# Cleanup of the macaron kernel: build-truncation parameter, a bf16 scratch constant and a per-pass constant taken out

A Trainium2 kernel in raw Bass, reviewed for correctness before it was run.

## The reference

~~~python
import numpy as np
import jax
import jax.numpy as jnp
def _softmax(x, axis=-1):
    return jax.nn.softmax(x, axis=axis)
def _gelu(x):
    return jax.nn.gelu(x, approximate=True)
def _silu(x):
    return jax.nn.silu(x)
def _sigmoid(x):
    return jax.nn.sigmoid(x)
def _layernorm(x, axis=-1, eps=1e-05):
    m = jnp.mean(x, axis=axis, keepdims=True)
    v = jnp.var(x, axis=axis, keepdims=True)
    return (x - m) / jnp.sqrt(v + eps)
def _scatter_add(tgt, idx, src, axis=0):
    return tgt.at[idx].add(src)
def _segment_sum(src, seg, n):
    return jax.ops.segment_sum(src, seg, n)
kernel_name = 'mk_macaron_d2_jaxref_r8_820016'
def setup_inputs(seed: int=0):
    np.random.seed(seed)
    _w = jnp.asarray
    def _L0_attn_setup():
        import jax, jax.numpy as jnp
        import numpy as np
        B, S, E, H = (2, 256, 128, 8)
        DH = E // H
        F = DH // 2
        key = jax.random.key(seed)
        ks = jax.random.split(key, 7)
        sc = E ** (-0.5)
        return {'x': jax.random.normal(ks[0], (B, S, E), dtype=jnp.float32), 'Wq': jax.random.normal(ks[1], (E, E), dtype=jnp.float32) * sc, 'Wk': jax.random.normal(ks[2], (E, E), dtype=jnp.float32) * sc, 'Wv': jax.random.normal(ks[3], (E, E), dtype=jnp.float32) * sc, 'norm_w': jnp.ones((H, DH), dtype=jnp.float32), 'Wo': jax.random.normal(ks[4], (E, E), dtype=jnp.float32) * sc, 'bo': jnp.zeros((E,), dtype=jnp.float32), 'diff_weight': jnp.float32(0.2)}
    _L0_attn_in = _L0_attn_setup()
    def _L0_ffn_setup():
        import jax, jax.numpy as jnp
        import numpy as np
        DIM = 128
        DEPTH = 6
        HEADS = 16
        DIM_HEAD = 64
        WINDOW = 32
        INNER = HEADS * DIM_HEAD
        DIM_INNER = int(DIM * 4 * 2 / 3)
        QK_SCALE = 8.0
        def shift_tokens(t):
            a, s = jnp.split(t, 2, -1)
            s = jnp.pad(s, ((0, 0), (1, 0), (0, 0)))[:, :-1]
            return jnp.concatenate([a, s], -1)
        def l2norm(t):
            return t / jnp.maximum(jnp.linalg.norm(t, axis=-1, keepdims=True), 1e-12)
        def rotate_half(x):
            x1, x2 = jnp.split(x, 2, -1)
            return jnp.concatenate([-x2, x1], -1)
        def rotary_tables(n):
            half = jnp.arange(0, DIM_HEAD, 2, dtype=jnp.float32)
            inv_freq = 1.0 / 10000.0 ** (half / DIM_HEAD)
            t = jnp.arange(n, dtype=jnp.float32)
            freqs = t[:, None] * inv_freq[None, :]
            freqs = jnp.concatenate([freqs, freqs], -1)
            base_scale = (half + 0.4 * DIM_HEAD) / (1.4 * DIM_HEAD)
            power = (t - n // 2) / (WINDOW // 2)
            scale = base_scale[None, :] ** power[:, None]
            scale = jnp.concatenate([scale, scale], -1)
            return (freqs, scale)
        def local_attention(q, k, v):
            b, h, n, d = q.shape
            w = WINDOW
            nw = n // w
            bq = q.reshape(b, h, nw, w, d)
            bk = k.reshape(b, h, nw, w, d)
            bv = v.reshape(b, h, nw, w, d)
            def look(t):
                p = jnp.pad(t, ((0, 0), (0, 0), (1, 0), (0, 0), (0, 0)))
                return jnp.concatenate([p[:, :, :nw], p[:, :, 1:]], axis=3)
            bk2, bv2 = (look(bk), look(bv))
            seq = jnp.arange(n).reshape(nw, w)
            seq_p = jnp.pad(seq, ((1, 0), (0, 0)), constant_values=-1)
            jt = jnp.concatenate([seq_p[:nw], seq_p[1:]], axis=1)
            it = seq[:, :, None]
            jb = jt[:, None, :]
            mask = (it < jb) | (it > jb + w) | (jb == -1)
            sim = jnp.einsum('bhwie,bhwje->bhwij', bq, bk2) * QK_SCALE
            sim = jnp.where(mask, -jnp.finfo(sim.dtype).max, sim)
            attn = jax.nn.softmax(sim, -1)
            out = jnp.einsum('bhwij,bhwje->bhwie', attn, bv2)
            return out.reshape(b, h, n, d)
        def attn_layer(x, Wqkv, qs, ksc, Wo):
            b, n, _ = x.shape
            qkv = x @ Wqkv
            q, k, v = jnp.split(qkv, 3, -1)
            sh = lambda t: t.reshape(b, n, HEADS, DIM_HEAD).transpose(0, 2, 1, 3)
            q, k, v = (sh(q), sh(k), sh(v))
            q = l2norm(q) * qs
            k = l2norm(k) * ksc
            freqs, scale = rotary_tables(n)
            cos, sin = (jnp.cos(freqs), jnp.sin(freqs))
            q = q * cos * scale + rotate_half(q) * sin * scale
            inv = 1.0 / scale
            k = k * cos * inv + rotate_half(k) * sin * inv
            out = local_attention(q, k, v)
            out = out.transpose(0, 2, 1, 3).reshape(b, n, INNER)
            return out @ Wo
        def ffn_layer(x, g, bln, W1, b1, W2, b2):
            mu = x.mean(-1, keepdims=True)
            var = ((x - mu) ** 2).mean(-1, keepdims=True)
            xn = (x - mu) / jnp.sqrt(var + 1e-05) * g + bln
            hg = xn @ W1 + b1
            a, gate = jnp.split(hg, 2, -1)
            return a * jax.nn.gelu(gate, approximate=False) @ W2 + b2
        key = jax.random.key(seed)
        ks = jax.random.split(key, 8)
        B, N = (2, 256)
        init = lambda k, shape: jax.random.normal(k, shape, jnp.float32) * 0.02
        return {'x': jax.random.normal(ks[0], (B, N, DIM), jnp.float32), 'Wqkv': init(ks[1], (DEPTH, DIM, 3 * INNER)), 'q_scale': jnp.ones((DEPTH, DIM_HEAD), jnp.float32), 'k_scale': jnp.ones((DEPTH, DIM_HEAD), jnp.float32), 'Wo': init(ks[2], (DEPTH, INNER, DIM)), 'ln_g': jnp.ones((DEPTH, DIM), jnp.float32), 'ln_b': jnp.zeros((DEPTH, DIM), jnp.float32), 'W1': init(ks[3], (DEPTH, DIM, 2 * DIM_INNER)), 'b1': jnp.zeros((DEPTH, 2 * DIM_INNER), jnp.float32), 'W2': init(ks[4], (DEPTH, DIM_INNER, DIM)), 'b2': jnp.zeros((DEPTH, DIM), jnp.float32)}
    _L0_ffn_in = _L0_ffn_setup()
    def _L1_attn_setup():
        import jax, jax.numpy as jnp
        import numpy as np
        B, T, E, H = (4, 256, 128, 16)
        S = E // H
        key = jax.random.key(seed)
        ks = jax.random.split(key, 4)
        x = jax.random.normal(ks[0], (B, T, E), dtype=jnp.float32)
        Wk = jax.random.normal(ks[1], (E, E), dtype=jnp.float32) * E ** (-0.5)
        Wq = jax.random.normal(ks[2], (E, E), dtype=jnp.float32) * E ** (-0.5)
        Wo = jax.random.normal(ks[3], (E, E), dtype=jnp.float32) * E ** (-0.5)
        bo = jnp.zeros((E,), dtype=jnp.float32)
        return {'x': x, 'Wk': Wk, 'Wq': Wq, 'Wo': Wo, 'bo': bo}
    _L1_attn_in = _L1_attn_setup()
    def _L1_ffn_setup():
        import jax, jax.numpy as jnp
        import numpy as np
        DIM = 128
        HIDDEN = 384
        SCALE = 1.0 / 127.0
        def _dequant(w_int, dtype):
            return w_int.astype(dtype) * jnp.asarray(SCALE, dtype)
        key = jax.random.key(seed)
        k_x, k_g, k_u, k_d = jax.random.split(key, 4)
        x = jax.random.normal(k_x, (4, 256, DIM), dtype=jnp.float32)
        w_gate = jax.random.randint(k_g, (HIDDEN, DIM), -127, 128, dtype=jnp.int32)
        w_up = jax.random.randint(k_u, (HIDDEN, DIM), -127, 128, dtype=jnp.int32)
        w_down = jax.random.randint(k_d, (DIM, HIDDEN), -127, 128, dtype=jnp.int32)
        return {'x': x, 'w_gate': w_gate, 'w_up': w_up, 'w_down': w_down}
    _L1_ffn_in = _L1_ffn_setup()
    _d = {'L0_attn_x': _L0_attn_in['x'], 'L0_attn_Wq': _L0_attn_in['Wq'], 'L0_attn_Wk': _L0_attn_in['Wk'], 'L0_attn_Wv': _L0_attn_in['Wv'], 'L0_attn_norm_w': _L0_attn_in['norm_w'], 'L0_attn_Wo': _L0_attn_in['Wo'], 'L0_attn_bo': _L0_attn_in['bo'], 'L0_attn_diff_weight': _L0_attn_in['diff_weight'], 'L0_ffn_Wqkv': _L0_ffn_in['Wqkv'], 'L0_ffn_q_scale': _L0_ffn_in['q_scale'], 'L0_ffn_k_scale': _L0_ffn_in['k_scale'], 'L0_ffn_Wo': _L0_ffn_in['Wo'], 'L0_ffn_ln_g': _L0_ffn_in['ln_g'], 'L0_ffn_ln_b': _L0_ffn_in['ln_b'], 'L0_ffn_W1': _L0_ffn_in['W1'], 'L0_ffn_b1': _L0_ffn_in['b1'], 'L0_ffn_W2': _L0_ffn_in['W2'], 'L0_ffn_b2': _L0_ffn_in['b2'], 'L1_attn_Wk': _L1_attn_in['Wk'], 'L1_attn_Wq': _L1_attn_in['Wq'], 'L1_attn_Wo': _L1_attn_in['Wo'], 'L1_attn_bo': _L1_attn_in['bo'], 'L1_ffn_w_gate': _L1_ffn_in['w_gate'], 'L1_ffn_w_up': _L1_ffn_in['w_up'], 'L1_ffn_w_down': _L1_ffn_in['w_down']}
    _x0 = _d['L0_attn_x']
    _d['L0_attn_x'] = jax.random.normal(jax.random.fold_in(jax.random.key(seed), 1), (8, 256, 128), dtype=_x0.dtype)
    del _x0
    return _d
def reference(L0_attn_x, L0_attn_Wq, L0_attn_Wk, L0_attn_Wv, L0_attn_norm_w, L0_attn_Wo, L0_attn_bo, L0_attn_diff_weight, L0_ffn_Wqkv, L0_ffn_q_scale, L0_ffn_k_scale, L0_ffn_Wo, L0_ffn_ln_g, L0_ffn_ln_b, L0_ffn_W1, L0_ffn_b1, L0_ffn_W2, L0_ffn_b2, L1_attn_Wk, L1_attn_Wq, L1_attn_Wo, L1_attn_bo, L1_ffn_w_gate, L1_ffn_w_up, L1_ffn_w_down):
    def _L0_attn_ref(x, Wq, Wk, Wv, norm_w, Wo, bo, diff_weight):
        import jax, jax.numpy as jnp
        import numpy as np
        B, S, E, H = (2, 256, 128, 8)
        DH = E // H
        F = DH // 2
        b, s, e = x.shape
        qs = (x @ Wq.T).reshape(b, s, H, 2, F)
        ks_ = (x @ Wk.T).reshape(b, s, H, 2, F)
        vs = (x @ Wv.T).reshape(b, s, H, DH)
        scale = F ** (-0.5)
        scores = jnp.einsum('bqhif,bkhif->ibhqk', qs, ks_) * scale
        atts = jax.nn.softmax(scores, axis=-1)
        att = atts[0] - diff_weight * atts[1]
        o = jnp.einsum('bhqk,bkhe->bqhe', att, vs)
        eps = jnp.finfo(o.dtype).eps
        rms = jax.lax.rsqrt(jnp.mean(o * o, axis=(-2, -1), keepdims=True) + eps)
        normed = (o * rms * norm_w).reshape(b, s, e)
        return (normed @ Wo.T + bo) * (1.0 - diff_weight)
    def _L0_ffn_ref(x, Wqkv, q_scale, k_scale, Wo, ln_g, ln_b, W1, b1, W2, b2):
        import jax, jax.numpy as jnp
        import numpy as np
        DIM = 128
        DEPTH = 6
        HEADS = 16
        DIM_HEAD = 64
        WINDOW = 32
        INNER = HEADS * DIM_HEAD
        DIM_INNER = int(DIM * 4 * 2 / 3)
        QK_SCALE = 8.0
        def shift_tokens(t):
            a, s = jnp.split(t, 2, -1)
            s = jnp.pad(s, ((0, 0), (1, 0), (0, 0)))[:, :-1]
            return jnp.concatenate([a, s], -1)
        def l2norm(t):
            return t / jnp.maximum(jnp.linalg.norm(t, axis=-1, keepdims=True), 1e-12)
        def rotate_half(x):
            x1, x2 = jnp.split(x, 2, -1)
            return jnp.concatenate([-x2, x1], -1)
        def rotary_tables(n):
            half = jnp.arange(0, DIM_HEAD, 2, dtype=jnp.float32)
            inv_freq = 1.0 / 10000.0 ** (half / DIM_HEAD)
            t = jnp.arange(n, dtype=jnp.float32)
            freqs = t[:, None] * inv_freq[None, :]
            freqs = jnp.concatenate([freqs, freqs], -1)
            base_scale = (half + 0.4 * DIM_HEAD) / (1.4 * DIM_HEAD)
            power = (t - n // 2) / (WINDOW // 2)
            scale = base_scale[None, :] ** power[:, None]
            scale = jnp.concatenate([scale, scale], -1)
            return (freqs, scale)
        def local_attention(q, k, v):
            b, h, n, d = q.shape
            w = WINDOW
            nw = n // w
            bq = q.reshape(b, h, nw, w, d)
            bk = k.reshape(b, h, nw, w, d)
            bv = v.reshape(b, h, nw, w, d)
            def look(t):
                p = jnp.pad(t, ((0, 0), (0, 0), (1, 0), (0, 0), (0, 0)))
                return jnp.concatenate([p[:, :, :nw], p[:, :, 1:]], axis=3)
            bk2, bv2 = (look(bk), look(bv))
            seq = jnp.arange(n).reshape(nw, w)
            seq_p = jnp.pad(seq, ((1, 0), (0, 0)), constant_values=-1)
            jt = jnp.concatenate([seq_p[:nw], seq_p[1:]], axis=1)
            it = seq[:, :, None]
            jb = jt[:, None, :]
            mask = (it < jb) | (it > jb + w) | (jb == -1)
            sim = jnp.einsum('bhwie,bhwje->bhwij', bq, bk2) * QK_SCALE
            sim = jnp.where(mask, -jnp.finfo(sim.dtype).max, sim)
            attn = jax.nn.softmax(sim, -1)
            out = jnp.einsum('bhwij,bhwje->bhwie', attn, bv2)
            return out.reshape(b, h, n, d)
        def attn_layer(x, Wqkv, qs, ksc, Wo):
            b, n, _ = x.shape
            qkv = x @ Wqkv
            q, k, v = jnp.split(qkv, 3, -1)
            sh = lambda t: t.reshape(b, n, HEADS, DIM_HEAD).transpose(0, 2, 1, 3)
            q, k, v = (sh(q), sh(k), sh(v))
            q = l2norm(q) * qs
            k = l2norm(k) * ksc
            freqs, scale = rotary_tables(n)
            cos, sin = (jnp.cos(freqs), jnp.sin(freqs))
            q = q * cos * scale + rotate_half(q) * sin * scale
            inv = 1.0 / scale
            k = k * cos * inv + rotate_half(k) * sin * inv
            out = local_attention(q, k, v)
            out = out.transpose(0, 2, 1, 3).reshape(b, n, INNER)
            return out @ Wo
        def ffn_layer(x, g, bln, W1, b1, W2, b2):
            mu = x.mean(-1, keepdims=True)
            var = ((x - mu) ** 2).mean(-1, keepdims=True)
            xn = (x - mu) / jnp.sqrt(var + 1e-05) * g + bln
            hg = xn @ W1 + b1
            a, gate = jnp.split(hg, 2, -1)
            return a * jax.nn.gelu(gate, approximate=False) @ W2 + b2
        for i in range(DEPTH):
            x = attn_layer(shift_tokens(x), Wqkv[i], q_scale[i], k_scale[i], Wo[i]) + x
            x = ffn_layer(shift_tokens(x), ln_g[i], ln_b[i], W1[i], b1[i], W2[i], b2[i]) + x
        return x
    def _L1_attn_ref(x, Wk, Wq, Wo, bo):
        import jax, jax.numpy as jnp
        import numpy as np
        B, T, E, H = (4, 256, 128, 16)
        S = E // H
        b, t, e = x.shape
        h, s = (H, E // H)
        scale = e ** (-0.25)
        k = (x @ Wk).reshape(b, t, h, s).transpose(0, 2, 1, 3)
        q = (x @ Wq).reshape(b, t, h, s).transpose(0, 2, 1, 3)
        v = (x @ Wk).reshape(b, t, h, s).transpose(0, 2, 1, 3)
        dot = jnp.einsum('bhqd,bhkd->bhqk', q * scale, k * scale)
        attn = jax.nn.softmax(dot, axis=-1)
        out = jnp.einsum('bhqk,bhkd->bhqd', attn, v)
        out = out.transpose(0, 2, 1, 3).reshape(b, t, e)
        return out @ Wo + bo
    def _L1_ffn_ref(x, w_gate, w_up, w_down):
        import jax, jax.numpy as jnp
        import numpy as np
        DIM = 128
        HIDDEN = 384
        SCALE = 1.0 / 127.0
        def _dequant(w_int, dtype):
            return w_int.astype(dtype) * jnp.asarray(SCALE, dtype)
        wg = _dequant(w_gate, x.dtype)
        wu = _dequant(w_up, x.dtype)
        wd = _dequant(w_down, x.dtype)
        gate = jnp.einsum('bsd,hd->bsh', x, wg)
        up = jnp.einsum('bsd,hd->bsh', x, wu)
        h = jax.nn.silu(gate) * up
        return jnp.einsum('bsh,dh->bsd', h, wd)
    x = L0_attn_x
    x = x + 0.5 * _L0_ffn_ref(_layernorm(x, axis=-1), L0_ffn_Wqkv, L0_ffn_q_scale, L0_ffn_k_scale, L0_ffn_Wo, L0_ffn_ln_g, L0_ffn_ln_b, L0_ffn_W1, L0_ffn_b1, L0_ffn_W2, L0_ffn_b2)
    x = x + _L0_attn_ref(_layernorm(x, axis=-1), L0_attn_Wq, L0_attn_Wk, L0_attn_Wv, L0_attn_norm_w, L0_attn_Wo, L0_attn_bo, L0_attn_diff_weight)
    x = x + 0.5 * _L0_ffn_ref(_layernorm(x, axis=-1), L0_ffn_Wqkv, L0_ffn_q_scale, L0_ffn_k_scale, L0_ffn_Wo, L0_ffn_ln_g, L0_ffn_ln_b, L0_ffn_W1, L0_ffn_b1, L0_ffn_W2, L0_ffn_b2)
    x = x + 0.5 * _L1_ffn_ref(_layernorm(x, axis=-1), L1_ffn_w_gate, L1_ffn_w_up, L1_ffn_w_down)
    x = x + _L1_attn_ref(_layernorm(x, axis=-1), L1_attn_Wk, L1_attn_Wq, L1_attn_Wo, L1_attn_bo)
    x = x + 0.5 * _L1_ffn_ref(_layernorm(x, axis=-1), L1_ffn_w_gate, L1_ffn_w_up, L1_ffn_w_down)
    return x
_drawn_inputs = setup_inputs
def setup_inputs(seed=0):
    import zlib
    import numpy as np
    out = dict(_drawn_inputs(seed))
    spreads = {'L0_attn_norm_w': (1.0, 0.2),
     'L0_attn_bo': (0.0, 0.1),
     'L0_ffn_q_scale': (1.0, 0.6),
     'L0_ffn_k_scale': (1.0, 0.6),
     'L0_ffn_ln_g': (1.0, 0.6),
     'L0_ffn_ln_b': (0.0, 0.8),
     'L0_ffn_b1': (0.0, 0.413),
     'L0_ffn_b2': (0.0, 0.1),
     'L1_attn_bo': (0.0, 0.8)}
    factors = {'L1_attn_Wk': 8.0, 'L1_attn_Wq': 8.0, 'L1_attn_Wo': 8.0}
    for name, (base, spread) in spreads.items():
        noise = np.random.default_rng([zlib.crc32(name.encode()), seed]).standard_normal(out[name].shape)
        drawn = base * np.exp(spread * noise) if base else spread * noise
        out[name] = jnp.asarray(drawn.astype(out[name].dtype))
    for name, factor in factors.items():
        out[name] = (out[name] * factor).astype(out[name].dtype)
    return out
~~~

## The kernel before

This version passed the check below.

Parts that the change does not touch are left out, as marked.

~~~python
import numpy as np
from contextlib import ExitStack
import concourse.bass as bass
from concourse import mybir
P = 128
GROUPS, QUADS, WINDOWS, WIN = 2, 4, 8, 32
SEQS, TOKENS = GROUPS * QUADS, WINDOWS * WIN
TILES = GROUPS * WINDOWS
BATCH = 512
BATCHES = SEQS * TOKENS // BATCH
DEPTH, HEADS, DH = 6, 16, 64
PAIRS = HEADS // 2
INNER = HEADS * DH
FF = int(P * 4 * 2 / 3)
FFC = [128, 128, FF - 256]
QK_SCALE = 8.0
HID = 384
PASSES = 2
MASKED = -1e30
def shape_constants():
    half = np.arange(0, DH, 2, dtype=np.float32)
    inv_freq = (1.0 / 10000.0 ** (half / DH)).astype(np.float32)
    t = np.arange(TOKENS, dtype=np.float32)
    freqs = t[:, None] * inv_freq[None, :]
    freqs = np.concatenate([freqs, freqs], -1).astype(np.float64)
    base = ((half + np.float32(0.4 * DH)) / np.float32(1.4 * DH)).astype(np.float64)
    power = (t.astype(np.float64) - TOKENS // 2) / (WIN // 2)
    scale = base[None, :] ** power[:, None]
    scale = np.concatenate([scale, scale], -1)
    sign = np.where(np.arange(DH) < DH // 2, -1.0, 1.0)[None, :]
    cos, sin = np.cos(freqs), np.sin(freqs) * sign
    tabs = np.stack([cos * scale, sin * scale, cos / scale, sin / scale])
    tabs = tabs.reshape(4, WINDOWS, 1, WIN, DH)
    tabs = np.broadcast_to(tabs, (4, WINDOWS, QUADS, WIN, DH))
    tabs = tabs.reshape(4, WINDOWS, P, DH).transpose(2, 0, 1, 3)
    i = np.arange(P)[:, None] % WIN
    j = np.arange(WIN)[None, :]
    own, prev = np.where(j <= i, 0.0, MASKED), np.where(j >= i, 0.0, MASKED)
    none = np.full((P, WIN), MASKED)
    mask = np.stack([np.concatenate(x, 1) for x in ([own, none], [prev, own], [own, prev])], 1)
    return (np.ascontiguousarray(tabs, np.float32), np.ascontiguousarray(mask, np.float32),
            np.eye(P, dtype=np.float32))
def macaron(nc, x, w, cst, out, stop_after=99):
    fp32, bf16, i32 = mybir.dt.float32, mybir.dt.bfloat16, mybir.dt.int32
    ALU, ACT, AX = mybir.AluOpType, mybir.ActivationFunctionType, mybir.AxisListType
    with ExitStack() as ctx:
        ctx.enter_context(nc.allow_non_contiguous_dma(reason="a layer's vectors, one element a partition"))
        def sb(name, shape, dt=fp32):
            return ctx.enter_context(nc.sbuf_tensor(name, shape, dt))
        def sem(name):
            return ctx.enter_context(nc.semaphore(name))
        X = sb("X", [P, GROUPS, WINDOWS + 1, P])
        Y = sb("Y", [P, GROUPS, WINDOWS + 1, P])
        ident = sb("ident", [P, P])
        ident_bf = sb("ident_bf", [P, P], bf16)
        ones = sb("ones", [P, P])
        mean_w = sb("mean_w", [P, P])
        mhalf = sb("mhalf", [P, 1])
        zero_bf = sb("zero_bf", [P, P], bf16)
        mask_bf = sb("mask_bf", [P, 3, DH], bf16)
        tabs = sb("tabs", [P, 4, WINDOWS, DH])
        wqkv = sb("wqkv", [P, 3 * INNER])
        wo = sb("wo", [P, PAIRS, P])
        w1 = sb("w1", [P, 2 * FF])
        w2 = sb("w2", [P, 3, P])
        b1 = sb("b1", [P, 6])
        lnp = sb("lnp", [P, 3])
        qks = sb("qks", [P, 2, DH])
        rot = sb("rot", [P, 4, WINDOWS, DH])
        xst = sb("xst", [P, 2, P])
        sq = sb("sq", [P, 2, BATCH])
        t1 = sb("t1", [P, 2, 4, BATCH])
        t2 = sb("t2", [P, 2, BATCH])
        ss = sb("ss", [P, 2, 32])
        rn = sb("rn", [P, 2, 2, 32])
        qT = sb("qT", [P, PAIRS, P])
        kT = [sb(f"kT{g}", [P, PAIRS, QUADS, 2, 2, WIN]) for g in range(2)]
        mx = sb("mx", [P, 2, HEADS])
        pr = sb("pr", [P, 2, PAIRS, 2, DH])
        sm = sb("sm", [P, 2, HEADS])
        rs = sb("rs", [P, 2, HEADS])
        pT = sb("pT", [P, PAIRS, P])
        vj = [sb(f"vj{g}", [P, QUADS, 2, BATCH]) for g in range(2)]
        osb = sb("osb", [P, PAIRS, 2, DH])
        oT = sb("oT", [P, PAIRS, 2, P])
        xs = sb("xs", [P, BATCHES, BATCH])
        vs = xs[:, :, :].rearrange("p (g a) n -> p g a n", g=2)
        cen = sb("cen", [P, BATCHES, BATCH])
        sqd = sb("sqd", [P, BATCHES, BATCH])
        ve = sb("ve", [P, TILES])
        rstd = sb("rstd", [P, TILES])
        wraw = sb("wraw", [P, 7, P])
        iraw = tabs[:, :, :, :].rearrange("p a w d -> p (a w d)")[:, 0:3 * HID].rearrange("p (m n) -> p m n", m=3).bitcast(i32)
        wi = vj[0][:, :, :, :].rearrange("p j a n -> p (j a n)")[:, 0:3 * HID].rearrange("p (m n) -> p m n", m=3)
        vec = sb("vec", [P, 8])
        t1f = t1[:, :, :, :].rearrange("p g c n -> p (g c) n")
        pe_ring = pr[:, :, :, :, :].rearrange("p g m a k -> p (g m a k)").rearrange("p (r t k) -> p r t k", r=4, k=TOKENS)
        pn_ring = t1f[:, 0:2, :].rearrange("p r (t k) -> p r t k", t=2)
        pnT = t1f[:, 2:4, :].rearrange("p r (t k) -> p r t k", t=2)
        qz = kT[0][:, :, :, :, :, :].rearrange("p m j a s k -> p (m j a s k)").rearrange("p (r a k) -> p r a k", r=4, a=4)
        kp = t1f[:, 6:8, :].rearrange("p c (r k) -> p (c r) k", k=TOKENS)
        vpad = osb[:, :, :, :].rearrange("p m a d -> p (m a d)").rearrange("p (t h d) -> p t h d", t=2, d=32)
        oTf = oT[:, :, :, :].rearrange("p m g c -> p (m g c)").rearrange("p (n k) -> p n k", k=TOKENS)
        ys, on, osq, on2, odg, ott = (oTf[:, k, :] for k in range(6))
        rotf = rot[:, :, :, :].rearrange("p a w d -> p (a w d)")
        wqp, wkp = (rotf[:, 512 * k:512 * k + 512].rearrange("p (n d) -> p n d", d=32) for k in range(2))
        wv, wot = (rotf[:, 1024 + P * k:1152 + P * k] for k in range(2))
        nm = sb("nm", [P, HEADS, 2])
        dsum = sb("dsum", [P, HEADS, 2])
        drc = sb("drc", [P, 2, HEADS, 2])
        ave = sb("ave", [P, 2])
        ars = sb("ars", [P, 2])
        gl = sq
        hh = t1[:, :, 0:3, :]
        QB = [ctx.enter_context(nc.psum_tensor(f"QB{i}", [P, BATCH], fp32)) for i in range(2)]
        TB = [ctx.enter_context(nc.psum_tensor(f"TB{i}", [P, BATCH], fp32)) for i in range(2)]
        SB = [ctx.enter_context(nc.psum_tensor(f"SB{i}", [P, BATCH], fp32)) for i in range(2)]
        OB = [ctx.enter_context(nc.psum_tensor(f"OB{i}", [P, BATCH], fp32)) for i in range(2)]
        LNB = [QB[0], QB[1], TB[0], TB[1]]
        FFB = [SB[0], SB[1], OB[0], OB[1]]
        names = """cst_ld cst_done mask_done ln_xn x_ld xt_done xt_ev
            ln_mean ln_cen ln_sqd ln_ss ln_ve ln_rs ln_dg ln_bc ln_out
            wqkv_ld wo_ld ff_ld qs_ld tab_done xst_done
            qkv_done sq_done ss_done rot_done add_done nrm_max nrm_pow qn_done kn_done v_done vj_ld0 vj_ld1
            qkt_done qkt_ev sc_done mx_done sub_done exp_done sum_done rs_done
            pt_done pt_ev pv_done on_done ot_done ot_ev y_done y_add
            xs_done h_done gelu_done hm_done f_done y_ready x_done
            raw_ld int_ld vec_done wt_done wt_ev wdup_done wi_cv wi_done wi_ev n_out
            ys_done aqk_done aqk_ev aq_ev av_done av_ev as_done am_done ae_done ac_done ad_done an_half an_done at_done at_ev apv_done
            a_on a_sq a_ss a_ve a_rs a_dg a_bc a_on2 a_y a_yt
            on_T on_ev out_st""".split()
        S = {n: sem(n) for n in names}
        def batch(b, t):
            h, g = divmod(b, 2)
            return t[:, g, 1 + 4 * h:5 + 4 * h, :].rearrange("p w c -> p (w c)")
        def natural(ap):
            return [ap[s].rearrange("(w i) e -> i w e", i=WIN) for s in range(SEQS)]
        PHASES = [("stack", 0), ("attend", 0), ("stack", 1), ("ffn", 0), ("attend", 1), ("ffn", 1)]
        X_BEFORE = [0, 4, 12, 16, 20, 28, 32]
        NORM_NO = [0, 1 + DEPTH, 2 + DEPTH, 3 + 2 * DEPTH, 4 + 2 * DEPTH, 5 + 2 * DEPTH]
        def run(stack, attention, ffn):
            for k, (kind, p) in enumerate(PHASES[:stop_after]):
                {"stack": stack, "attend": attention, "ffn": ffn}[kind](p, NORM_NO[k], X_BEFORE[k])
        X_TOTAL = X_BEFORE[min(stop_after, len(PHASES))]
        DIFF = 0
        DHS = [16, 8]
        QS = [8.0 ** -0.5, float(P) ** -0.5]
        UNITS = [8, 16]
        ROWS = 16
        def unit_ready(kind, i):
            if not 0 <= i < ROWS:
                return None
            return i if kind else (i // 2 if i % 2 else None)
        def seq_cols(t, gq, jq):
            return t[:, bass.ds(gq, 1), 1:1 + WINDOWS, bass.ds(jq * WIN, WIN)].rearrange("p g w i -> p (g w) i")
        nat = xs[:, :, :].rearrange("p b (t e) -> p (b t) e", e=P)
        def nat_tile(b, t):
            return b % 2 * WINDOWS + b // 2 * 4 + t
        block = ctx.enter_context(nc.Block())
        CREDIT = 2
        PER_PASS = DEPTH * TILES
        def tile0(p, l):
            return l * TILES + (CREDIT + p * PER_PASS)
        def layer0(p, l):
            return l + p * DEPTH
        def ln_no(p, l):
            return l + ((DEPTH + 2) * p + 1)
        @block.sync
        def _(sp):
            sp.sem_inc(S["vj_ld0"], 128)
            sp.sem_inc(S["vj_ld1"], 128)
            for k, (dst, src) in enumerate(((tabs[:, :, :, :], cst[0]), (ident[:, :], cst[2]))):
                sp.dma_start(dst, src).then_inc(S["cst_ld"], 16)
            sp.dma_start(xs[:, 3, 0:3 * DH], cst[1].rearrange("p a b -> p (a b)")).then_inc(S["cst_ld"], 16)
            sp.wait_ge(S["mask_done"], 1)
            for s, src in enumerate(natural(x)):
                g, j = divmod(s, QUADS)
                sp.dma_start(nat[32 * j:32 * j + 32, g * WINDOWS:(g + 1) * WINDOWS, :], src).then_inc(S["x_ld"], 16)
            for k, n in enumerate(("L0_attn_Wq", "L0_attn_Wk", "L0_attn_Wv", "L0_attn_Wo", "L1_attn_Wq", "L1_attn_Wk", "L1_attn_Wo")):
                sp.dma_start(wraw[:, k, :], w[n]).then_inc(S["raw_ld"], 16)
            for k, src in ((0, w["L0_attn_diff_weight"].unsqueeze(0).to_broadcast([P, 1])),
                           (3, w["L0_attn_norm_w"].rearrange("h (d o) -> (h d) o", o=1)),
                           (4, w["L0_attn_bo"].rearrange("(p o) -> p o", o=1)), (6, w["L1_attn_bo"].rearrange("(p o) -> p o", o=1))):
                sp.dma_start(vec[:, k:k + 1], src).then_inc(S["raw_ld"], 16)
            def stack(p, N0, xb):
                with sp.Fori(0, DEPTH) as l:
                    G, L = tile0(p, l), layer0(p, l)
                    sp.wait_ge(S["qkv_done"], G * 6)
                    sp.dma_start(wqkv[:, :], w["L0_ffn_Wqkv"][bass.ds(l, 1), :, :].rearrange("a p n -> p (a n)"),
                                 max_dma_last_dim=16384).then_inc(S["wqkv_ld"], 16)
                    sp.wait_ge(S["tab_done"], L * 4 + 4)
                    for k, n in enumerate(("L0_ffn_q_scale", "L0_ffn_k_scale")):
                        sp.dma_start(qks[:, k, :], w[n][bass.ds(l, 1), :].to_broadcast([P, DH])).then_inc(S["qs_ld"], 16)
                    sp.wait_ge(S["y_done"], L * WINDOWS + 1)
                    sp.dma_start(wo[:, :, :], w["L0_ffn_Wo"][bass.ds(l, 1), :, :].rearrange("a (m p) n -> p (a m) n", p=P)).then_inc(S["wo_ld"], 16)
                    sp.wait_ge(S["y_ready"], (L + (p + 1)) * BATCHES)
                    sp.dma_start(w1[:, :], w["L0_ffn_W1"][bass.ds(l, 1), :, :].rearrange("a p n -> p (a n)")).then_inc(S["ff_ld"], 16)
                    sp.dma_start(w2[:, 0:2, :], w["L0_ffn_W2"][bass.ds(l, 1), 0:256, :].rearrange("a (m p) n -> p (a m) n", p=P)).then_inc(S["ff_ld"], 16)
                    sp.dma_start(w2[0:FFC[2], 2, :], w["L0_ffn_W2"][bass.ds(l, 1), 256:FF, :].rearrange("a p n -> p (a n)")).then_inc(S["ff_ld"], 16)
                    for half in range(2):
                        o = half * FF
                        sp.dma_start(b1[:, 3 * half:3 * half + 2], w["L0_ffn_b1"][bass.ds(l, 1), o:o + 256].rearrange("a (m p) -> p (a m)", p=P)).then_inc(S["ff_ld"], 16)
                        sp.dma_start(b1[0:FFC[2], 3 * half + 2:3 * half + 3], w["L0_ffn_b1"][bass.ds(l, 1), o + 256:o + FF].rearrange("a p -> p a")).then_inc(S["ff_ld"], 16)
                    for k, n in enumerate(("L0_ffn_ln_g", "L0_ffn_ln_b", "L0_ffn_b2")):
                        sp.dma_start(lnp[:, k:k + 1], w[n][bass.ds(l, 1), :].rearrange("a p -> p a")).then_inc(S["ff_ld"], 16)
                    def spread(G, w_par, g):
                        sp.wait_ge(S["v_done"], G * 2 + 2)
                        for j in range(QUADS):
                            for h2 in range(2):
                                sp.dma_start(vj[g][64 * h2 + 32 * w_par:64 * h2 + 32 * w_par + 32, j, h2, :],
                                             vs[32 * j:32 * j + 32, g, h2, :]).then_inc(S[f"vj_ld{g}"], 16)
                    with sp.Fori(0, WINDOWS // 2) as wp:
                        for k in range(4):
                            spread(G + wp * 4 + k, k // 2, k % 2)
            run(stack, lambda *a: None, lambda *a: None)
            if stop_after > 3:
                sp.wait_ge(S["tab_done"], 4 * DEPTH * PASSES + 4)
                for k, n in enumerate(("L1_ffn_w_gate", "L1_ffn_w_up")):
                    sp.dma_start(iraw[:, k, :].rearrange("p (c d) -> p c d", d=P), w[n].rearrange("(c p) d -> p c d", p=P)).then_inc(S["int_ld"], 16)
                sp.dma_start(iraw[:, 2, :], w["L1_ffn_w_down"]).then_inc(S["int_ld"], 16)
            sp.wait_ge(S["on_ev"], 4)
            for s, dst in enumerate(natural(out)):
                g, j = divmod(s, QUADS)
                sp.dma_start(dst, nat[32 * j:32 * j + 32, g * WINDOWS:(g + 1) * WINDOWS, :]).then_inc(S["out_st"], 16)
            sp.wait_ge(S["out_st"], 16 * SEQS)
        @block.gpsimd
        def _(gp):
            gp.memset(ones[:, :], 1.0).then_inc(S["cst_done"], 1)
            gp.wait_ge(S["cst_done"], 5)
            def power(N):
                for h in range(2):
                    gp.wait_ge(S["ln_ve"], N * 2 + h + 1)
                    gp.tensor_tensor(rstd[:, 8 * h:8 * h + 8], ve[:, 8 * h:8 * h + 8], mhalf[:, 0:1].to_broadcast([P, 8]), ALU.pow).then_inc(S["ln_rs"], 1)
            def project(G, g):
                for k in range(2):
                    for c in (2 * k, 2 * k + 1):
                        gp.wait_ge(S["rot_done"], G * 8 + 2 * c + 2)
                        gp.tensor_tensor(t1[:, g, c, :], t1[:, g, c, :], t2[:, c % 2, :], ALU.add).then_inc(S["add_done"], 1)
                    gp.wait_ge(S["nrm_max"], G * 2 + k + 1)
                    if k == 0:
                        gp.wait_ge(S["qn_done"], G - 1)
                    else:
                        gp.wait_ge(S["kn_done"], G - 1)
                    gp.tensor_tensor(rn[:, g, 1, 16 * k:16 * k + 16], rn[:, g, 0, 16 * k:16 * k + 16],
                                     mhalf[:, 0:1].to_broadcast([P, 16]), ALU.pow).then_inc(S["nrm_pow"], 1)
                gp.wait_ge(S["nrm_pow"], G * 2 + 2)
                gp.wait_ge(S["add_done"], G * 4 + 4)
                t = t1[:, g, 2:4, :].rearrange("p c (h d) -> p (c h) d", d=DH)
                r = rn[:, g, 1, 16:32].unsqueeze(2).to_broadcast([P, 16, DH])
                gp.tensor_tensor(t, t, r, ALU.mult).then_inc(S["kn_done"], 1)
            gp.sem_inc(S["nrm_pow"], 2 * CREDIT)
            gp.sem_inc(S["tab_done"], 4)
            gp.sem_inc(S["a_rs"], 1)
            gp.sem_inc(S["add_done"], 4 * CREDIT)
            gp.sem_inc(S["kn_done"], CREDIT)
            def attention(kind, N0, xb):
                power(N0)
                if kind == DIFF:
                    with gp.Fori(0, SEQS) as q:
                        gp.wait_ge(S["a_ve"], q + 2)
                        gp.tensor_tensor(ars[:, :], ave[:, :], mhalf[:, 0:1].to_broadcast([P, 2]), ALU.pow).then_inc(S["a_rs"], 1)
            def ffn(q, N0, xb):
                power(N0)
            def stack(p, N0, xb):
                power(N0)
                with gp.Fori(0, DEPTH) as l:
                    G, L = tile0(p, l), layer0(p, l)
# ... lines 268 to 270 left out
                    for k in range(4):
# ... lines 272 to 274 left out
                        gp.tensor_tensor(rot[:, k, :, :].rearrange("p w (t d) -> p w t d", t=2),
                                         tabs[:, k, :, :].rearrange("p w (t d) -> p w t d", t=2),
                                         s.to_broadcast([P, WINDOWS, 2, DH // 2]), ALU.mult).then_inc(S["tab_done"], 1)
                    with gp.Fori(0, WINDOWS) as v:
                        for g in range(2):
# ... lines 280 to 283 left out
        def _(pe):
            for n, k in (("qkv_done", 6), ("qkt_done", 4), ("sc_done", 2), ("pt_done", 2), ("pv_done", 2), ("ot_done", 2)):
                pe.sem_inc(S[n], k * CREDIT)
            for n, k in (("y_done", 1), ("aqk_done", 4), ("av_done", 1), ("as_done", ROWS), ("at_done", UNITS[0]), ("apv_done", 1),
                         ("a_ss", 1), ("a_bc", 1), ("a_y", 1)):
# ... lines 289 to 389 left out
            def attend(base, L, W, n, p, parts=(True, True, True), beside=None):
                a, b, c = parts
                g = n % 2
                G = base + n
# ... lines 394 to 428 left out
            def feed_forward(p, L, N, staged):
                pe.wait_ge(S["ff_ld"], (L + 1) * 160)
                K = L * (BATCHES * 3) + CREDIT
# ... lines 432 to 459 left out
            def x_ready(xb):
                if xb == 0:
                    return lambda b: pe.wait_ge(S["xt_ev"], b + 1)
                return lambda b: pe.wait_ge(S["x_done"], xb)
            def ffn(q, N0, xb):
                if q == 0:
# ... lines 466 to 472 left out
                L = PASSES * DEPTH + q
                K = L * (BATCHES * 3) + CREDIT
# ... lines 475 to 493 left out
            def attention(kind, N0, xb):
# ... lines 495 to 507 left out
                with pe.Fori(0, SEQS) as s:
                    Q = s + (SEQS * kind + 1)
                    U = s * units + (SEQS * UNITS[0] * kind + UNITS[0])
                    pe.wait_ge(S["ys_done"], Q + 1)
                    pe.wait_ge(S["ae_done"], Q * ROWS)
                    for k, wp in enumerate((wqp, wkp)):
                        for h in range(2):
                            for r_ in range(2):
# ... lines 516 to 569 left out
            def stack(p, N0, xb):
                norm(N0, lambda b: batch(b, X), x_ready(xb))
                with pe.Fori(0, DEPTH) as l:
                    G, L, N = tile0(p, l), layer0(p, l), ln_no(p, l)
                    W = L * WINDOWS
# ... lines 575 to 589 left out
            def to_tokens():
                for b in range(BATCHES):
                    pe.wait_ge(S["x_done"], X_TOTAL)
                    for t in range(4):
                        last = pe.transpose(LNB[b][:, P * t:P * t + P], batch(b, X)[:, P * t:P * t + P], ident[:, :])
# ... lines 595 to 597 left out
        def _(act):
            act.sem_inc(S["sq_done"], 4 * CREDIT)
            act.sem_inc(S["xst_done"], 3 * CREDIT)
            act.sem_inc(S["v_done"], 2 * CREDIT)
            act.sem_inc(S["qkt_ev"], 6 * CREDIT)
            act.sem_inc(S["exp_done"], 2 * CREDIT)
            act.sem_inc(S["pt_ev"], 2 * CREDIT)
            act.sem_inc(S["ot_ev"], 2 * CREDIT)
            act.sem_inc(S["gelu_done"], CREDIT)
            for n, k in (("aqk_ev", 6), ("ae_done", ROWS), ("at_ev", UNITS[0]), ("a_sq", 1)):
                act.sem_inc(S[n], k)
# ... lines 609 to 623 left out
            def attend(base, n, w0, y_no, parts=(True, True, True), beside=None):
# ... lines 625 to 640 left out
                if beside:
                    beside()
                if a and n < TILES - 1:
                    stage(G + 1, w0 + (n + 1) // 2, 1 - g)
                if b:
# ... lines 646 to 678 left out
            def ffn(q, N0, xb):
                squares(N0)
                L = PASSES * DEPTH + q
                K = L * (BATCHES * 3) + CREDIT
# ... lines 683 to 686 left out
            def attention(kind, N0, xb):
                squares(N0)
                units = UNITS[kind]
                with act.Fori(0, SEQS) as s:
                    Q = s + (SEQS * kind + 1)
                    U = s * units + (SEQS * UNITS[0] * kind + UNITS[0])
# ... lines 693 to 721 left out
            def stack(p, N0, xb):
                squares(N0)
                with act.Fori(0, DEPTH) as l:
                    G, L, N = tile0(p, l), layer0(p, l), ln_no(p, l)
                    act.wait_ge(S["y_ready"], (L + p) * BATCHES + 2)
                    W = L * WINDOWS
                    for n in range(3):
                        attend(G, n, 0, W + (n - 2) // 2, (True, n >= 1, n >= 2))
                    with act.Fori(0, 3) as v:
                        act.wait_ge(S["y_ready"], (L + p + 1) * BATCHES)
                        for n in range(3, 7):
                            attend(G + v * 4, n, v * 2, W + v * 2 + (n - 2) // 2)
                    attend(G, 15, 0, W + 6)
                    attend(G, 16, 0, W + 7, (False, True, True))
                    attend(G, 17, 0, W + 7, (False, False, True), lambda: squares(N, (0,)))
                    K = L * (BATCHES * 3) + CREDIT
                    act.wait_ge(S["ff_ld"], (L + 1) * 160)
                    for i in range(3 * BATCHES):
                        b, c = divmod(i, 3)
                        act.wait_ge(S["h_done"], L * (BATCHES * 6) + 2 * i + 1)
                        act.wait_ge(S["hm_done"], K + (i - 2 + 1))
                        r = slice(0, FFC[c])
                        act.activation(gl[r, i % 2, :], FFB[(2 * i) % 4][r, :], ACT.Gelu, bias=b1[r, 3 + c:4 + c]).then_inc(S["gelu_done"], 1)
                        if i == 2:
                            squares(N, (1,))
            run(stack, attention, ffn)
            for b in range(BATCHES):
                act.wait_ge(S["on_T"], b + 1)
                act.activation(nat[:, nat_tile(b, 0):nat_tile(b, 4), :].rearrange("p t e -> p (t e)"), LNB[b][:, :], ACT.Copy).then_inc(S["on_ev"], 1)
        @block.vector
        def _(dve):
            dve.sem_inc(S["rot_done"], 8 * CREDIT)
            dve.sem_inc(S["ss_done"], 4 * CREDIT)
            dve.sem_inc(S["mx_done"], 2 * CREDIT)
            dve.sem_inc(S["nrm_max"], 2 * CREDIT)
            dve.sem_inc(S["qn_done"], CREDIT)
            dve.sem_inc(S["sub_done"], 2 * CREDIT)
            dve.sem_inc(S["sum_done"], CREDIT)
            dve.sem_inc(S["rs_done"], CREDIT)
            dve.sem_inc(S["on_done"], 2 * CREDIT)
            dve.sem_inc(S["hm_done"], CREDIT)
            for n, k in (("y_add", 1), ("ys_done", 1), ("aq_ev", 4), ("av_ev", 1), ("am_done", ROWS), ("ac_done", ROWS), ("ad_done", UNITS[0]),
                         ("an_half", UNITS[0]), ("an_done", UNITS[0]), ("a_on", 1), ("a_ve", 1), ("a_dg", 2), ("a_on2", 1), ("a_yt", 1)):
                dve.sem_inc(S[n], k)
            dve.wait_ge(S["cst_ld"], 48)
            dve.tensor_copy(mask_bf[:, :, :].rearrange("p a b -> p (a b)"), xs[:, 3, 0:3 * DH]).then_inc(S["mask_done"], 1)
            dve.tensor_copy(ident_bf[:, :], ident[:, :]).then_inc(S["cst_done"], 1)
            dve.memset(mean_w[:, :], 1.0 / P).then_inc(S["cst_done"], 1)
            dve.memset(mhalf[:, :], -0.5).then_inc(S["cst_done"], 1)
            dve.memset(zero_bf[:, :], 0.0)
            for g in range(2):
                dve.memset(kT[g][:, :, :, :, :, :], 0.0)
                dve.memset(vj[g][:, :, :, :], 0.0)
            dve.memset(Y[:, :, 0, :], 0.0).then_inc(S["cst_done"], 1)
            def centre(N, h, src, ready):
                for b in (2 * h, 2 * h + 1):
                    dve.wait_ge(S["ln_mean"], N * BATCHES + b + 1)
                    ready(b)
                    dve.tensor_tensor(cen[:, b, :], src(b), LNB[b][:, :], ALU.subtract).then_inc(S["ln_cen"], 1)
            def guarded(N, h):
                dve.wait_ge(S["ln_ss"], N * BATCHES + 2 * h + 2)
                dve.tensor_scalar(ve[:, 8 * h:8 * h + 8], LNB[2 * h][:, 0:8], 1e-5, None, ALU.add).then_inc(S["ln_ve"], 1)
            def diagonals(N, h):
                dve.wait_ge(S["ln_rs"], N * 2 + h + 1)
                for b in (2 * h, 2 * h + 1):
                    dve.tensor_tensor(sqd[:, b, :].rearrange("p (t k) -> p t k", k=P), ident[:, :].unsqueeze(1).to_broadcast([P, 4, P]),
                                      rstd[:, 4 * b:4 * b + 4].unsqueeze(2).to_broadcast([P, 4, P]), ALU.mult).then_inc(S["ln_dg"], 1)
            def scale(N, h, dst, done, affine=None):
                for b in (2 * h, 2 * h + 1):
                    dve.wait_ge(S["ln_bc"], N * BATCHES + b + 1)
                    dve.tensor_tensor(dst(b), cen[:, b, :], LNB[b][:, :], ALU.mult).then_inc(S["ln_xn" if affine else done], 1)
                    if affine:
                        dve.wait_ge(S["ln_xn"], affine(b))
                        dve.tensor_scalar(dst(b), dst(b), lnp[:, 0:1], lnp[:, 1:2], ALU.mult, ALU.add).then_inc(S[done], 1)
            def norm(N, src, ready, dst, done):
                for h in range(2):
                    centre(N, h, src, ready)
                for h in range(2):
                    guarded(N, h)
                for h in range(2):
                    diagonals(N, h)
                for h in range(2):
                    scale(N, h, dst, done)
            def attend(base, n, w_a, w_c, y_no, parts=(True, True, True), beside=None):
                a, b, c = parts
                g, G = n % 2, base + n
                def rotate(c4):
                    k = 2 * (c4 // 2)
                    dve.wait_ge(S["sq_done"], G * 4 + c4 + 1)
                    dve.wait_ge(S["add_done"], G * 4 + c4 - 1)
                    q = QB[c4 % 2][:, :].rearrange("p (h t d) -> p h t d", t=2, d=DH // 2)
                    cos = rot[:, k, bass.ds(w_a, 1), :]
                    sin = rot[:, k + 1, bass.ds(w_a, 1), :]
# ... lines 815 to 873 left out
            def x_ready(xb):
                if xb == 0:
                    return lambda b: dve.wait_ge(S["xt_ev"], b + 1)
                return lambda b: dve.wait_ge(S["x_done"], xb)
            def ffn(q, N0, xb):
                if q == 0:
                    dve.wait_ge(S["int_ld"], 48)
                    for m in range(3):
                        dve.tensor_scalar(wqkv[:, HID * m:HID * m + HID], iraw[:, m, :], float(np.float32(1.0 / 127.0)), None, ALU.mult).then_inc(S["wi_cv"], 1)
                    for m in range(3):
                        dve.wait_ge(S["wi_done"], m + 1)
                        dve.tensor_copy(wi[:, m, :], FFB[m][:, 0:HID]).then_inc(S["wi_ev"], 1)
                norm(N0, lambda b: batch(b, X), x_ready(xb), lambda b: cen[:, b, :], "n_out")
                L = PASSES * DEPTH + q
                K = L * (BATCHES * 3) + CREDIT
# ... lines 889 to 901 left out
            def attention(kind, N0, xb):
# ... lines 903 to 926 left out
                with dve.Fori(0, GROUPS) as gq, dve.Fori(0, QUADS) as jq:
                    s = gq * QUADS + jq
                    Q = s + (SEQS * kind + 1)
                    U = s * units + (SEQS * UNITS[0] * kind + UNITS[0])
# ... lines 931 to 989 left out
            def stack(p, N0, xb):
# ... lines 991 to 994 left out
                with dve.Fori(0, DEPTH) as l:
                    G, L, N = tile0(p, l), layer0(p, l), ln_no(p, l)
                    dve.wait_ge(S["tab_done"], L * 4 + 8)
                    dve.wait_ge(S["y_ready"], (L + p + 1) * BATCHES)
                    W = L * WINDOWS
# ... lines 1000 to 1021 left out
                    def first_scale():
                        guarded(N, 0)
                        diagonals(N, 0)
                    attend(G, 16, 0, 7, W + 7, (False, True, True), first_half)
                    centre(N, 0, lambda b: xs[:, b, :], staged)
                    attend(G, 17, 0, 7, W + 7, (False, False, True), first_scale)
                    dve.wait_ge(S["y_add"], W + (WINDOWS + 1))
                    dve.wait_ge(S["vj_ld1"], (W + (WINDOWS + 1)) * 128)
                    dve.wait_ge(S["ff_ld"], (L + 1) * 160)
                    scale(N, 0, lambda b: cen[:, b, :], "ln_out", lambda b: L * BATCHES + b + 1)
                    stage(1)
                    K = L * (BATCHES * 3) + CREDIT
                    def join(b):
                        dve.wait_ge(S["f_done"], L * BATCHES + b + 1)
                        dve.scalar_tensor_tensor(batch(b, Y), QB[b % 2][:, :], lnp[:, 2:3], batch(b, Y), ALU.add, ALU.add).then_inc(S["y_ready"], 1)
                    for i in range(3 * BATCHES):
                        b, c = divmod(i, 3)
                        dve.wait_ge(S["h_done"], L * (BATCHES * 6) + 2 * i + 2)
                        dve.wait_ge(S["gelu_done"], K + i + 1)
                        if c == 0 and b >= 2:
                            dve.wait_ge(S["f_done"], L * BATCHES + b - 1)
                        r = slice(0, FFC[c])
                        dve.scalar_tensor_tensor(hh[r, b % 2, c, :], FFB[(2 * i + 1) % 4][r, :], b1[r, c:c + 1], gl[r, i % 2, :],
                                                 ALU.add, ALU.mult).then_inc(S["hm_done"], 1)
                        if i == 2:
                            centre(N, 1, lambda b: xs[:, b, :], staged)
                        elif i == 3:
                            guarded(N, 1)
                        elif i == 5:
                            diagonals(N, 1)
                            join(0)
                            join(1)
                            scale(N, 1, lambda b: cen[:, b, :], "ln_out", lambda b: L * BATCHES + b + 1)
                    join(2)
                    join(3)
                for b in range(BATCHES):
                    dve.wait_ge(S["y_ready"], (DEPTH * (p + 1) + p) * BATCHES + b + 1)
                    dve.scalar_tensor_tensor(batch(b, X), batch(b, Y), 0.5, batch(b, X), ALU.mult, ALU.add).then_inc(S["x_done"], 1)
            run(stack, attention, ffn)
INPUTS = ["L0_attn_Wq", "L0_attn_Wk", "L0_attn_Wv", "L0_attn_norm_w", "L0_attn_Wo", "L0_attn_bo",
          "L0_attn_diff_weight", "L0_ffn_Wqkv", "L0_ffn_q_scale", "L0_ffn_k_scale", "L0_ffn_Wo", "L0_ffn_ln_g",
          "L0_ffn_ln_b", "L0_ffn_W1", "L0_ffn_b1", "L0_ffn_W2", "L0_ffn_b2", "L1_attn_Wk", "L1_attn_Wq",
          "L1_attn_Wo", "L1_attn_bo", "L1_ffn_w_gate", "L1_ffn_w_up", "L1_ffn_w_down"]
def build_program(nc, inputs, stop_after=99):
    fp32 = mybir.dt.float32
    arrays, aps = {}, {}
    for name in ["L0_attn_x"] + INPUTS:
        a = np.ascontiguousarray(inputs[name])
        if a.ndim == 0:
            a = a.reshape(1)
        arrays[name] = a
        aps[name] = nc.dram_tensor(name, a.shape, mybir.dt.from_np(a.dtype), kind="ExternalInput").ap()
    cst = []
    for name, a in zip(("rotary", "mask", "identity"), shape_constants()):
        arrays[name] = a
        cst.append(nc.dram_tensor(name, a.shape, fp32, kind="ExternalInput").ap())
    out = nc.dram_tensor("out", (SEQS, TOKENS, P), fp32, kind="ExternalOutput").ap()
    macaron(nc, aps["L0_attn_x"], aps, cst, out, stop_after)
    return arrays
def kernel(**inputs):
    import concourse.bacc as bacc
    from concourse.bass_utils import run_bass_kernel_spmd
    nc = bacc.Bacc("TRN2", target_bir_lowering=False, num_devices=1)
    arrays = build_program(nc, inputs)
    r = run_bass_kernel_spmd(nc, [arrays], core_ids=[0])
    return r.results[0]["out"]
~~~

## The change

The kernel always builds all six phases now, so the `stop_after` parameter that could truncate the program goes away in `macaron`, `build_program` and the sync block. The constant tile `zero_bf` and its memset are dropped, and `PER_PASS` is folded into `tile0`. The instruction streams of the full program should stay as they were, apart from one start-up memset, with 256 bytes per partition of SBUF given back.

~~~diff
--- before.py
+++ after.py
@@ -39,9 +39,9 @@
     none = np.full((P, WIN), MASKED)
     mask = np.stack([np.concatenate(x, 1) for x in ([own, none], [prev, own], [own, prev])], 1)
     return (np.ascontiguousarray(tabs, np.float32), np.ascontiguousarray(mask, np.float32),
             np.eye(P, dtype=np.float32))
-def macaron(nc, x, w, cst, out, stop_after=99):
+def macaron(nc, x, w, cst, out):
     fp32, bf16, i32 = mybir.dt.float32, mybir.dt.bfloat16, mybir.dt.int32
     ALU, ACT, AX = mybir.AluOpType, mybir.ActivationFunctionType, mybir.AxisListType
     with ExitStack() as ctx:
         ctx.enter_context(nc.allow_non_contiguous_dma(reason="a layer's vectors, one element a partition"))
@@ -55,9 +55,8 @@
         ident_bf = sb("ident_bf", [P, P], bf16)
         ones = sb("ones", [P, P])
         mean_w = sb("mean_w", [P, P])
         mhalf = sb("mhalf", [P, 1])
-        zero_bf = sb("zero_bf", [P, P], bf16)
         mask_bf = sb("mask_bf", [P, 3, DH], bf16)
         tabs = sb("tabs", [P, 4, WINDOWS, DH])
         wqkv = sb("wqkv", [P, 3 * INNER])
         wo = sb("wo", [P, PAIRS, P])
@@ -138,11 +137,11 @@
         PHASES = [("stack", 0), ("attend", 0), ("stack", 1), ("ffn", 0), ("attend", 1), ("ffn", 1)]
         X_BEFORE = [0, 4, 12, 16, 20, 28, 32]
         NORM_NO = [0, 1 + DEPTH, 2 + DEPTH, 3 + 2 * DEPTH, 4 + 2 * DEPTH, 5 + 2 * DEPTH]
         def run(stack, attention, ffn):
-            for k, (kind, p) in enumerate(PHASES[:stop_after]):
+            for k, (kind, p) in enumerate(PHASES):
                 {"stack": stack, "attend": attention, "ffn": ffn}[kind](p, NORM_NO[k], X_BEFORE[k])
-        X_TOTAL = X_BEFORE[min(stop_after, len(PHASES))]
+        X_TOTAL = X_BEFORE[-1]
         DIFF = 0
         DHS = [16, 8]
         QS = [8.0 ** -0.5, float(P) ** -0.5]
         UNITS = [8, 16]
@@ -157,11 +156,10 @@
         def nat_tile(b, t):
             return b % 2 * WINDOWS + b // 2 * 4 + t
         block = ctx.enter_context(nc.Block())
         CREDIT = 2
-        PER_PASS = DEPTH * TILES
         def tile0(p, l):
-            return l * TILES + (CREDIT + p * PER_PASS)
+            return l * TILES + (CREDIT + p * DEPTH * TILES)
         def layer0(p, l):
             return l + p * DEPTH
         def ln_no(p, l):
             return l + ((DEPTH + 2) * p + 1)
@@ -212,13 +210,12 @@
                     with sp.Fori(0, WINDOWS // 2) as wp:
                         for k in range(4):
                             spread(G + wp * 4 + k, k // 2, k % 2)
             run(stack, lambda *a: None, lambda *a: None)
-            if stop_after > 3:
-                sp.wait_ge(S["tab_done"], 4 * DEPTH * PASSES + 4)
-                for k, n in enumerate(("L1_ffn_w_gate", "L1_ffn_w_up")):
-                    sp.dma_start(iraw[:, k, :].rearrange("p (c d) -> p c d", d=P), w[n].rearrange("(c p) d -> p c d", p=P)).then_inc(S["int_ld"], 16)
-                sp.dma_start(iraw[:, 2, :], w["L1_ffn_w_down"]).then_inc(S["int_ld"], 16)
+            sp.wait_ge(S["tab_done"], 4 * DEPTH * PASSES + 4)
+            for k, n in enumerate(("L1_ffn_w_gate", "L1_ffn_w_up")):
+                sp.dma_start(iraw[:, k, :].rearrange("p (c d) -> p c d", d=P), w[n].rearrange("(c p) d -> p c d", p=P)).then_inc(S["int_ld"], 16)
+            sp.dma_start(iraw[:, 2, :], w["L1_ffn_w_down"]).then_inc(S["int_ld"], 16)
             sp.wait_ge(S["on_ev"], 4)
             for s, dst in enumerate(natural(out)):
                 g, j = divmod(s, QUADS)
                 sp.dma_start(dst, nat[32 * j:32 * j + 32, g * WINDOWS:(g + 1) * WINDOWS, :]).then_inc(S["out_st"], 16)
@@ -767,9 +764,8 @@
             dve.tensor_copy(mask_bf[:, :, :].rearrange("p a b -> p (a b)"), xs[:, 3, 0:3 * DH]).then_inc(S["mask_done"], 1)
             dve.tensor_copy(ident_bf[:, :], ident[:, :]).then_inc(S["cst_done"], 1)
             dve.memset(mean_w[:, :], 1.0 / P).then_inc(S["cst_done"], 1)
             dve.memset(mhalf[:, :], -0.5).then_inc(S["cst_done"], 1)
-            dve.memset(zero_bf[:, :], 0.0)
             for g in range(2):
                 dve.memset(kT[g][:, :, :, :, :, :], 0.0)
                 dve.memset(vj[g][:, :, :, :], 0.0)
             dve.memset(Y[:, :, 0, :], 0.0).then_inc(S["cst_done"], 1)
@@ -1061,9 +1057,9 @@
 INPUTS = ["L0_attn_Wq", "L0_attn_Wk", "L0_attn_Wv", "L0_attn_norm_w", "L0_attn_Wo", "L0_attn_bo",
           "L0_attn_diff_weight", "L0_ffn_Wqkv", "L0_ffn_q_scale", "L0_ffn_k_scale", "L0_ffn_Wo", "L0_ffn_ln_g",
           "L0_ffn_ln_b", "L0_ffn_W1", "L0_ffn_b1", "L0_ffn_W2", "L0_ffn_b2", "L1_attn_Wk", "L1_attn_Wq",
           "L1_attn_Wo", "L1_attn_bo", "L1_ffn_w_gate", "L1_ffn_w_up", "L1_ffn_w_down"]
-def build_program(nc, inputs, stop_after=99):
+def build_program(nc, inputs):
     fp32 = mybir.dt.float32
     arrays, aps = {}, {}
     for name in ["L0_attn_x"] + INPUTS:
         a = np.ascontiguousarray(inputs[name])
@@ -1075,9 +1071,9 @@
     for name, a in zip(("rotary", "mask", "identity"), shape_constants()):
         arrays[name] = a
         cst.append(nc.dram_tensor(name, a.shape, fp32, kind="ExternalInput").ap())
     out = nc.dram_tensor("out", (SEQS, TOKENS, P), fp32, kind="ExternalOutput").ap()
-    macaron(nc, aps["L0_attn_x"], aps, cst, out, stop_after)
+    macaron(nc, aps["L0_attn_x"], aps, cst, out)
     return arrays
 def kernel(**inputs):
     import concourse.bacc as bacc
     from concourse.bass_utils import run_bass_kernel_spmd
~~~

## The check

The check is the build for the chip, then a run in the instruction-level simulator with its race detector on. The run must end, and the outputs must be finite and agree with the reference within bounds. The ways it can end:

A. it passes
B. a data race: two accesses to the same memory (SBUF, PSUM or DRAM) that nothing orders, a PSUM bank conflict among them
C. a semaphore race: a wait that different increments can meet, or an increment or clear that is not ordered with a wait and can change what the wait sees
D. deadlock or hang: instructions wait on each other for ever, whether the build finds the cycle, the simulator stops, or the run times out
E. NaN or inf turns up in an output or on the way
F. wrong values: finite, but they differ from the reference by more than the check allows
G. a read of memory that was never written or still holds another tile's data, or an access out of bounds
H. the build refuses the kernel: no space, an operand or instruction that the hardware rules do not allow, or a check of the builder such as low-precision accumulation
I. the chip stops the program with an error

## The review, before the run

The version before the change passed, so the question is what differs in the emitted program and whether every removed name is really gone.

**Phase list.** With the default `stop_after=99`, `PHASES[:stop_after]` was all six phases, and `run` now walks the same six. `kernel` called `build_program(nc, inputs)` without the argument, so no caller in the file breaks. `X_BEFORE[min(99, 6)]` was `X_BEFORE[6]`, which is 32; `X_BEFORE[-1]` is the same entry. The steps 4, 8, 4, 4, 8, 4 sum to 32, so the `x_done` wait in `to_tokens` is unchanged.

**Tile numbering.** `PER_PASS` was `DEPTH * TILES`, which is 6 × 16 = 96. `CREDIT + p * DEPTH * TILES` is 2 for pass 0 and 98 for pass 1, as before. `p` is a Python integer from `PHASES`, and the bracket keeps it one constant added to `l * TILES`. The expression on the loop register has the same form, and all waits derived from `G` keep their values.

**Sync block.** `if stop_after > 3` was true, so the dedented body was already emitted.
- Its wait is `4 * DEPTH * PASSES + 4`, or 52. GpSimd supplies 4 as credit plus 4 in each of 12 layers, also 52.
- The wait protects `iraw`, which aliases `tabs`: the last reads of `tabs` are the multiplies that raise `tab_done`.
- Three DMAs raise `int_ld` to 48, matching `dve.wait_ge(S["int_ld"], 48)`.

**The memset.** `dve.memset(zero_bf[:, :], 0.0)` carried no increment.
- `cst_done` still receives five: `ones` on GpSimd, then `ident_bf`, `mean_w`, `mhalf` and `Y` on Vector. `gp.wait_ge(S["cst_done"], 5)` is still met exactly.
- No wait hung on the removed instruction. Its neighbours write `mhalf` and `kT`, which are disjoint, so it separated no write from a read on the same engine.
- The Vector stream still ends its set-up with the `Y` memset and its increment, after the `kT` and `vj` memsets.

**SBUF layout.** `zero_bf` was [128, 128] bf16, 256 bytes per partition. Tensors allocated after it can move down by 256 bytes, a multiple of 32 and of every element size used, so operand alignment is preserved (the Trainium skill, "SBUF — State Buffer", requires a multiple of the element size). Space only gets easier. Aliases such as `iraw`, `wi`, `qz`, `kp` and `rotf` are views of named tensors and move with them. The neighbour `mhalf` is read as `mhalf[:, 0:1].to_broadcast(...)`, which stays inside its tensor.

**PSUM and numerics.** No bank allocation, visible matmul, activation or dtype changes. The arithmetic is the same unless a hidden line used the zero tile.

**Least trusted place.** The removed names may survive in lines that are not shown, chiefly on the tensor engine. A 128×128 bf16 zero tile could be an operand of a dummy matmul that opens a PSUM bank. A leftover `zero_bf`, `PER_PASS` or `stop_after` would raise a name error while the program is built, before any simulation.

The visible code gives no such use. `mask_bf` and `ident_bf` have the shapes needed to seed the score banks with the mask through a matmul. The block-diagonal padding is done by the memsets of `kT` and `vj`, and later counts use `PASSES * DEPTH` or `tile0`. All visible uses of the three names are removed together. This suspicion is closed only by the consistency of the removal, not by reading every line.

**Races and deadlock.** No semaphore operation was added, moved or removed, so the ordering graph is the earlier one minus an unordered leaf. A timing shift from one short memset cannot alter a check based on ordering.

Chances: A 93%, B 1%, C 0.5%, D 0.5%, E 0.5%, F 0.5%, G 0.5%, H 3%, I 0.5%.

Forecast: A.

## The result

The version passed the check.

## Which parts matter

Each of these was run through the same check:

- the change without its part at lines 43 to 43 (from `def macaron(nc, x, w, cst, out, stop_after=99):`) of the kernel before: passed the check

## Why

The change removes names and one start-up instruction. For each removal the program the machine gets is the earlier one, or the earlier one without something nothing visible depended on.

**Phase list and final count.** The default `stop_after=99` already kept all six phases, and `run` now walks `enumerate(PHASES)`. `X_BEFORE[min(99, 6)]` and `X_BEFORE[-1]` are both 32, the value `to_tokens` waits for with `pe.wait_ge(S["x_done"], X_TOTAL)`. A slip to the entry before it would give 28. The output transposes could then read X while the last `ffn` phase still updates it, which would be a race.

**Tile numbering.** `CREDIT + p * DEPTH * TILES` is 2 for `p` = 0 and 98 for `p` = 1, as with `PER_PASS` = 96. Writing `p * TILES` instead would give 18 in the second pass. There `sp.wait_ge(S["qkv_done"], G * 6)` would ask for 108 instead of 588 in the first trip of the layer loop. A wait that early would no longer by itself keep the load of `wqkv` behind the matmuls that read it.

**Sync block.** The condition `stop_after > 3` was true, so its body was already emitted. `sp.wait_ge(S["tab_done"], 4 * DEPTH * PASSES + 4)` asks for 52. GpSimd supplies 4 with `gp.sem_inc(S["tab_done"], 4)` and 4 in each of 12 layers. The wait matters because `iraw` is a view of `tabs`. Had it gone with the condition, no wait at this place would state that the rotary multiplies of the last layer have read `tabs` before the integer weights land. Whether the earlier `v_done` waits in the same stream also imply it cannot be told from the lines shown. The three loads raise `int_ld` to 48, which is what `dve.wait_ge(S["int_ld"], 48)` needs.

**The dropped memset.** `dve.memset(zero_bf[:, :], 0.0)` carried no increment. `cst_done` still gets one from GpSimd and four from Vector: `ident_bf`, `mean_w`, `mhalf` and the slice of `Y`. That meets `gp.wait_ge(S["cst_done"], 5)` exactly. In code order GpSimd waits straight after its own memset, and Vector raises the other four in its set-up. Had the removed line held one of the five, the count would have stopped at 4 and GpSimd would have waited for ever.

The increment on the `Y` memset still stands last, after the memsets of `kT` and `vj`, which have none of their own.

**Space.** One tile of 256 bytes per partition is gone. If later tensors move down by that amount, fp32 and bf16 alignment is kept. The views `iraw`, `wi`, `qz`, `kp` and `rotf` are taken from named tensors, so they follow any move. The actual addresses are not shown.

**What the runs settle.** The full version passed. `run` calls every phase while the program is built, so no executed line still needs `zero_bf`, `PER_PASS` or `stop_after`. This closes the doubt about the lines left out.

The second run kept the old signature `def macaron(nc, x, w, cst, out, stop_after=99):` and also passed. There the parameter is unused: `build_program` no longer passes it, and the lines that read it are gone. That run shows the signature edit alone does not decide the outcome and says nothing about the other edits. Restoring any other part by itself, and each slip above, was not run.

## On a chip

The Trainium skill, "VectorE: DVE Perf Modes", says that on trn2 one intervening Vector instruction can hide a same-engine read after write that has no semaphore, so removing one could expose a stale read on the chip. Here the code gives the memset's neighbours as writes to `mhalf` and `kT`, with no read between them, so nothing visible relied on it. No chip run of this version is shown.

## The review in hindsight

The forecast was right. Two steps decided it: each changed expression was evaluated at its old values and compared (six phases, 32, 2 and 98, 52), and `cst_done` was counted up to exactly five after the memset was dropped. The place named as least trusted, a leftover use of a removed name, was a sound choice and was marked as not closed by reading; the pass closes it.

Two phrases were looser than the evidence. The memset is called an "unordered leaf", though it sat in Vector's in-order stream ahead of the `Y` memset whose increment follows it. What made it removable is that no visible instruction read its tile and it raised no semaphore. The sentence that a timing shift "cannot alter a check based on ordering" is also a general claim that nothing shown proves; the unchanged waits and increments were the ground to name.

## What to carry to other kernels

When a parameter is removed, evaluate every expression that used it at its old default and compare the numbers, above all the totals that feed semaphore waits. When an instruction is removed, check whether it carried an increment, whether anything reads its output, and whether it stood between a write and a read on the same engine; recount the semaphore its neighbours raise. When a condition is removed, keep the wait inside its body, since that wait may guard memory reused under another name, as `iraw` reuses `tabs`.
